# A change to a kernel

A Trainium2 kernel in raw Bass. Each change is traced through the code before it is run; then its result is given, and at the end why.

## The kernel

This version passes the check below. Parts that the changes do not touch are left out, as marked.

~~~python
import concourse.bass as bass
import numpy as np
from concourse import mybir
from contextlib import ExitStack
F32 = mybir.dt.float32
BF16 = mybir.dt.bfloat16
F16 = mybir.dt.float16
I32 = mybir.dt.int32
U32 = mybir.dt.uint32
ALU = mybir.AluOpType
ACT = mybir.ActivationFunctionType
AX = mybir.AxisListType
B, CH, IMG = 8, 3, 64
S, D = 256, 192
T = B * S
P = 128
NT = T // P
DC = D // 2
GP = 16
EMB = 64
H = 12
# ... lines 22 to 24 left out
E, FF = 8, 768
FC = FF // P
# ... lines 27 to 30 left out
class Chain:
    def __init__(self, eng, sem, turn=None, each=0):
        self.eng, self.sem, self.n, self.turn, self.each = eng, sem, 0, turn, each
    def link(self, ins):
        self.n += 1
        ins.then_inc(self.sem, 1)
        self.eng.wait_ge(self.sem, self.n if self.turn is None else self.turn * self.each + self.n)
    def end(self):
        assert self.n == self.each
class Core:
# ... lines 41 to 43 left out
        self.ident = self.sb("ident", [P, P], F32)
        self.ident16 = self.sb("ident16", [P, P], F16)
        self.identb = self.sb("identb", [P, P], BF16)
        self.scale = self.sb("scale", [P, 6], F32)
        self.unscale = self.sb("unscale", [P, 6], F32)
        self.peaks = self.sb("peaks", [P, 6, E], F32)
        self.peak = self.sb("peak", [P, 6], F32)
    def sb(self, name, shape, dt=F32, ctx=None):
        return (ctx or self.ctx).enter_context(self.nc.sbuf_tensor(name, shape, dt))
    def ps(self, name, shape, dt=F32, ctx=None):
        return (ctx or self.ctx).enter_context(self.nc.psum_tensor(name, shape, dt))
    def sem(self, name):
        self.sems.append(self.nc.alloc_semaphore(name))
        return self.sems[-1]
    def reuse_semaphores(self):
        self.nc.clear_and_free_semaphores(self.sems)
        self.sems = []
        self.nc.all_engine_barrier()
MATRICES = ("m0_w1", "m0_w2", "m1_w1", "m1_w2", "sh_w1", "sh_w2")
class Weigher:
    def __init__(self, c, a, tag, first, last, ctx, buffers=3):
        self.c, self.a, self.first, self.last = c, a, first, last
        self.pieces = [(m + down, e) for m in range(first, last, 2)
                       for e in range(a[MATRICES[m]].shape[0]) for down in range(2)]
# ... lines 68 to 75 left out
    def load(self, sp):
        for n in range(len(self.pieces)):
            if n >= 3:
                sp.wait_ge(self.weighed, n - 2)
            dst, src, _ = self.piece(n)
            sp.dma_start(dst, src).then_inc(self.staged[n % 3], 16)
    def weigh(self, dve, n):
        src, _, out = self.piece(n)
        dve.wait_ge(self.staged[n % 3], 16 * (n // 3 + 1))
        self.c.nc.vector.tensor_reduce(out, src, AX.X, ALU.max, apply_absolute_value=True)\
            .then_inc(self.weighed, 1)
# ... lines 87 to 91 left out
    def load_turn(self, sp, i):
        for q in range(4):
            if not isinstance(i, int) or i > 0:
                sp.wait_ge(self.weighed, i * 4 + q - 3)
            dst, src, _ = self.in_turn(i, q)
            sp.dma_start(dst, src).then_inc(self.staged[q], 16)
    def weigh_turn(self, dve, i, q):
        src, _, out = self.in_turn(i, q)
# ... lines 100 to 102 left out
    def offer(self, dve):
        m = slice(self.first, self.last)
        dve.wait_ge(self.weighed, len(self.pieces))
        self.c.nc.vector.tensor_reduce(self.c.peak[:, m], self.c.peaks[:, m, :], AX.X, ALU.max)\
# ... lines 107 to 112 left out
    def scales(self, dve, link):
        m, v = slice(self.first, self.last), self.c.nc.vector
        scale, unscale = self.c.scale[:, m], self.c.unscale[:, m]
        dve.wait_ge(self.reduced, 1)
        link(v.tensor_scalar(scale, scale, 2.0 ** -60, None, ALU.max))
# ... lines 118 to 125 stand in the diff
        idx2 = c.sb("idx2", [P, 2], I32, s)
        g0 = c.sb("g0", [P, 2, GP, B * CH], F32, s)
        g1 = c.sb("g1", [P, 8, B * 12], F32, s)
        g2 = c.sb("g2", [P, 2, B * 48], F32, s)
# ... lines 130 to 177 stand in the diff
                pool.memset(zero[:], 0.0).then_inc(zeroed, 1)
                pool.wait_ge(indexed, 48)
                for j in range(8):
# ... lines 181 to 185 left out
                for half in range(2):
                    for j in range(GP):
                        pool.indirect_dma_start(g0[:, half, j, :], None, a["p0"], bass.IndirectOffsetOnAxis(
                            ap=idx0[:, half, j:j + 1], axis=0)).then_inc(gathered0[half], 16)
# ... lines 190 to 196 stand in the diff
                        b = 4 * n + k
                        last = nc.tensor.transpose(pt[0:DC, n, k * P:(k + 1) * P], r1[:, b, :], c.ident[:])
                    last.then_inc(turned, 1)
                pe.wait_ge(ordered, 2)
                for n in range(2):
                    for k in range(4):
# ... lines 203 to 263 stand in the diff
                nc.vector.tensor_copy(r1[:].rearrange("p b (j f) -> p b j f", j=8),
                                      g1[:].rearrange("p j (b f) -> p b j f", b=B)).then_inc(ordered, 1)
# ... lines 266 to 309 stand in the diff
        pt = c.ps(f"{tag}_pt", [DC, 4, 512], F32, s)
        chain, spread, rooted, normed, turned, kept = (
            c.sem(f"{tag}_{n}") for n in ("chain", "spread", "rooted", "normed", "turned", "kept"))
        with nc.Block() as block:
# ... lines 314 to 322 stand in the diff
                nc.vector.tensor_scalar(rs[:], mv[:, :, 1], EPS, None, ALU.add).then_inc(spread, 1)
                dve.wait_ge(rooted, 1)
                steps.link(nc.vector.reciprocal(rs[:], sd[:]))
                for t in range(NT):
                    nc.vector.tensor_scalar(xn[:, t, :], c.h[:, t, :], mv[:, t, 0:1], rs[:, t:t + 1],
                                            ALU.subtract, ALU.mult).then_inc(normed, 1)
            @block.tensor
            def _(pe):
                for g in range(NT // 2):
                    pe.wait_ge(normed, 2 * g + 2)
                    if g >= 4:
                        pe.wait_ge(kept, g - 3)
                    for k in range(2):
                        for j in range(2):
                            last = nc.tensor.transpose(
                                pt[:, g % 4, k * S + j * P:k * S + (j + 1) * P],
                                xn[:, 2 * g + j, k * DC:(k + 1) * DC], c.ident[:])
# ... lines 340 to 346 stand in the diff
                    act.wait_ge(turned, g + 1)
                    act.activation(xnT[:, :, g * S:(g + 1) * S],
# ... lines 349 to 361 stand in the diff
             "i_s", "s_a", "i_a", "u_c", "s_c", "f_c", "u_y", "s_y", "f_y", "s_x", "i_x", "s_r", "i_r")
    with ExitStack() as s:
        xnT = c.sb("a0_xnT", [DC, 2, T], F32, s)
# ... lines 365 to 369 left out
        col = {n: sc[:, i:i + 1] for i, n in enumerate(names)}
        def scale_of(link, v, true_max, scale):
            link(v.tensor_scalar(scale, true_max, 1e-8, 1.0 / QMAX, ALU.max, ALU.mult))
# ... lines 373 to 379 stand in the diff
            magic = c.sb("a0_magic", [P, 1], F32, s1)
            win = c.sb("a0_win", [DC, 2, 3 * D], F32, s1)
            wof = c.sb("a0_wof", [DC, 2, D], F32, s1)
            qk = c.sb("a0_qk", [DC, 4, T], F32, s1)
            vf = c.sb("a0_vf", [P, NT, D], F32, s1)
            qki = c.sb("a0_qki", [DC, 4, T], BF16, s1)
            mx = c.sb("a0_mx", [P, 24], F32, s1)
            pq = c.ps("a0_pq", [P, 4, 512], F32, s1)
            loaded, chain, peaked, reduced, weighed, multiplied, kept, rounded, stored, xhigh, xlow, fixed, lifted = (
                c.sem(f"a0p_{n}") for n in ("loaded", "chain", "peaked", "reduced", "weighed", "multiplied", "kept",
                                            "rounded", "stored", "xhigh", "xlow", "fixed", "lifted"))
            with nc.Block() as block:
                @block.sync
                def _(sp):
                    sp.dma_start(win[:], a["w_in"]).then_inc(loaded, 16)
                    sp.dma_start(wof[:], a["w_out"]).then_inc(loaded, 16)
                    for m in range(4):
                        sp.wait_ge(rounded, m + 1)
                        sp.dma_start(scratch["qk"].rearrange("(m p) t -> m p t", p=DC)[m], qki[:, m, :])\
                          .then_inc(stored, 16)
                    sp.wait_ge(stored, 64)
                @block.gpsimd
                def _(pool):
                    pool.wait_ge(peaked, 1)
                    pool.partition_all_reduce(peak[:], top[:], P, RABS).then_inc(reduced, 1)
                    pool.wait_ge(peaked, 2)
                    pool.partition_all_reduce(peak[:, 2:5], top[:, 2:5], P, RABS).then_inc(reduced, 1)
                @block.tensor
                def _(pe):
                    pe.wait_ge(weighed, 1)
                    for g in range(24):
                        if g >= 4:
                            pe.wait_ge(kept, g - 3)
# ... lines 413 to 431 left out
                def _(act):
                    for n in range(4):
                        act.activation(xs[:, 0, :, n * 512:(n + 1) * 512], xnT[:, :, n * 512:(n + 1) * 512],
                                       ACT.Copy, scale=XS).then_inc(xhigh, 1)
                    for g in range(24):
                        act.wait_ge(multiplied, g + 1)
                        if g < 16:
                            act.activation(qk[:, g // 4, (g % 4) * 512:(g % 4 + 1) * 512], pq[0:DC, g % 4, :],
                                           ACT.Copy, scale=1.0 / XS).then_inc(kept, 1)
                        else:
                            t = 2 * (g - 16)
                            act.activation(vf[:, t:t + 2, :],
                                           pq[:, g % 4, 0:2 * D].rearrange("p (j d) -> p j d", j=2), ACT.Copy,
                                           scale=1.0 / XS).then_inc(kept, 1)
# ... lines 446 to 449 left out
                    act.activation(vf[:], vf[:], ACT.Identity, bias=magic[:], scale=col["f_v"]).then_inc(lifted, 1)
                @block.vector
                def _(dve):
# ... lines 453 to 458 left out
                    dve.wait_ge(loaded, 32)
# ... lines 460 to 506 left out
        with ExitStack() as s1:
# ... lines 508 to 511 left out
            half = c.sb("a0_half", [P, 1], F32, s1)
            ctx0 = c.sb("a0_ctx", [P, NT, D], F32, s1)
            with ExitStack() as s2:
# ... lines 515 to 545 left out
                loaded = (c.sem("a0m_loaded0"), c.sem("a0m_loaded1"))
# ... lines 547 to 551 left out
                    def _(sp):
                        load_heads(sp, loaded, scored)
                    @block.tensor
                    def _(pe):
                        score(pe, loaded, scored, read)
                    @block.gpsimd
                    def _(pool):
                        pool.wait_ge(peaked, 1)
                        pool.partition_all_reduce(peak[:, 5:6], top[:, 5:6], P, RMAX).then_inc(reduced, 1)
# ... lines 561 to 582 left out
                loaded = (c.sem("a0s_loaded0"), c.sem("a0s_loaded1"))
                read = (c.sem("a0s_read0"), c.sem("a0s_read1"))
                xrounded = c.sem("a0s_xrounded")
                summed = (c.sem("a0s_summed0"), c.sem("a0s_summed1"))
                scored, folded, maxed, biased = (
# ... lines 588 to 592 left out
                with nc.Block() as block:
                    @block.gpsimd
                    def _(pool):
                        nc.gpsimd.tensor_scalar(xnT[:], xnT[:], col["i_x"][0:DC], MAGIC, ALU.mult, ALU.add)\
                          .then_inc(xrounded, 1)
                        pool.wait_ge(xrounded, 1)
                        nc.gpsimd.tensor_scalar(xnT[:], xnT[:], MAGIC, col["s_x"][0:DC], ALU.subtract, ALU.mult)\
                          .then_inc(xrounded, 1)
                        pool.wait_ge(xrounded, 2)
                    @block.sync
                    def _(sp):
                        load_heads(sp, loaded, scored)
                    @block.tensor
                    def _(pe):
                        score(pe, loaded, scored, read)
                    @block.scalar
                    def _(act):
                        scale = act.alloc_register("a0_scale")
                        act.reg_load(scale, col["s_s"][0:1, :].bitcast(I32))
                        def exps(i, n):
                            act.wait_ge(biased, i * 12 + n + 1)
                            act.wait_ge(summed[n % 2], i * 6 + n // 2)
                            for r in range(4):
                                last = act.activation(
                                    ex[:, n % 2, r], v16p[:, bass.ds(i * 12 + n, 1), r, :], ACT.Exp,
                                    bias=nbp[:, bass.ds(i * 12 + n, 1), r], scale=scale,
# ... lines 619 to 664 left out
            NR = 6
            with ExitStack() as s2:
# ... lines 667 to 671 left out
                with ExitStack() as s3:
                    pr = c.ps("a0_pr", [NR * H, 2, 8, P], BF16, s3)
                    chain, peaked, reduced, scaled, logged, split, turned, kept, loaded = (
# ... lines 675 to 678 left out
                        def _(sp):
                            sp.dma_start(sel[:], a["sel6"]).then_inc(loaded, 16)
                            sp.wait_ge(loaded, 16)
                        @block.gpsimd
                        def _(pool):
                            pool.wait_ge(peaked, 1)
                            pool.partition_all_reduce(peak[:, 6:7], top[:, 6:7], P, RMAX).then_inc(reduced, 1)
                        @block.scalar
                        def _(act):
                            act.wait_ge(scaled, 1)
                            act.activation(lg[:], rc[:], ACT.Ln, scale=col["i_a"]).then_inc(logged, 1)
# ... lines 690 to 714 left out
                        def _(pe):
                            pe.wait_ge(split, 1)
                            for n in range(2):
                                for k in range(8):
                                    t = 8 * n + k
                                    last = nc.tensor.transpose(
                                        pr[:, n, k, :], parts[:, t // 2, t % 2].rearrange("p r h -> p (r h)"),
                                        c.identb[:])
                                last.then_inc(turned, 1)
# ... lines 724 to 728 left out
                pt = c.ps("a0_pt", [P, 3, 2, 2, S], F32, s2)
                pc = c.ps("a0_pc", [P, 2, 512], F32, s2)
                shifted = c.sem("a0c_shifted")
                raised, rounded, mixed = ([c.sem(f"a0c_{n}{j}") for j in range(3)]
# ... lines 733 to 735 left out
                weigher = Weigher(c, a, "a0w", 2, 4, s2, buffers=4)
                link_sem = c.sem("a0c_chain")
                with nc.Block() as block:
                    @block.sync
                    def _(sp):
                        weigher.load_turn(sp, 0)
                        with sp.Fori(1, B // 2) as i:
                            weigher.load_turn(sp, i)
                    @block.tensor
                    def _(pe):
                        def shift(i, n):
                            j = n % 3
                            pe.wait_ge(raised[j], i * 4 + n // 3)
                            for k in range(2):
                                h = 2 * (n % 6) + k
                                row = rows[:, bass.ds(i * 2 + n // 6, 1), :].to_broadcast([NR * H, 2, S])
# ... lines 752 to 788 left out
                    def _(pool):
                        pool.wait_ge(peaked, 1)
                        pool.partition_all_reduce(peak[:, 0:1], top[:, 0:1], P, RMAX).then_inc(reduced, 1)
                        weigher.reduce(pool)
                    @block.scalar
                    def _(act):
                        def turn(i):
                            for n in range(12):
                                j = n % 3
                                act.wait_ge(shifted, i * 12 + n + 1)
                                act.wait_ge(rounded[j], i * 4 + n // 3)
                                act.activation(e[:, j], pt[:, j], ACT.Exp, scale=col["s_s"]).then_inc(raised[j], 1)
                        turn(0)
                        with act.Fori(1, B // 2) as i:
                            turn(i)
# ... lines 804 to 839 left out
            with ExitStack() as s2:
# ... lines 841 to 847 left out
                st = c.sb("a0_st", [DC, 2, 4, 6], F32, s2)
# ... lines 849 to 853 left out
                chain, peaked, reduced, rounded, turned, kept, multiplied, ykept, spread, rooted, rdone, back, added = (
# ... lines 855 to 858 left out
                    def _(pool):
                        for n in range(2):
                            pool.wait_ge(peaked, n + 1)
                            pool.partition_all_reduce(peak[:, 0:2], top[:, 0:2], P, RMAX).then_inc(reduced, 1)
# ... lines 863 to 971 left out
def experts(c, a, scratch, layer, load_next=None, next_count=0):
# ... lines 973 to 982 left out
    W = 2 * FF
    with ExitStack() as s:
        xT = c.sb(f"{L}_xT", [P, 3, T], F16, s)
        w1 = c.sb(f"{L}_w1", [P, 2, E * W], F16, s)
        w2 = c.sb(f"{L}_w2", [P, 2, E * FC * D], F16, s)
# ... lines 988 to 996 left out
        with ExitStack() as s1:
            stage = c.sb(f"{L}_stage", [P, 4, W], F32, s1)
            xn = c.sb(f"{L}_xn", [P, NT, D], F32, s1)
# ... lines 1000 to 1009 left out
            st = c.sb(f"{L}_st", [P, NT, 6], F32, s1)
# ... lines 1011 to 1029 left out
            half = c.sb(f"{L}_half", [P, 2 * NT], F32, s1)
# ... lines 1031 to 1046 left out
            high, low, loaded = (c.sem(f"{L}_{n}") for n in ("high", "low", "loaded"))
# ... lines 1048 to 1052 left out
            consts = [(rw[:], f"{L}_rw"), (iota[:], "iota"), (tri[:], "tri"), (one[:], "one"),
# ... lines 1054 to 1345 left out
                def _(sp):
                    sp.dma_start(h_d[0:T].rearrange("(t p) d -> p t d", p=P), c.h[:]).then_inc(based, 16)
                    sp.wait_ge(based, 16)
                    if load_next:
                        load_next(sp, ahead)
                        sp.wait_ge(ahead, next_count)
# ... lines 1352 to 1518 left out
def shared_expert(c, a, xT, gT):
# ... lines 1520 to 1525 left out
    with ExitStack() as s:
        stage = c.sb("sh_stage", [P, 2, 2 * FF], F32, s)
        w1 = c.sb("sh_w1", [P, 2, 2 * FF], F16, s)
        w2 = c.sb("sh_w2", [P, 2, FC * D], F16, s)
# ... lines 1530 to 1535 left out
        py = c.ps("sh_py", [P, 4, 512], F32, s)
        loaded = [c.sem(f"sh_loaded{i}") for i in range(4)]
        whigh, wlow, united, upped, acted, hhigh, hlow, downed, added = (
            c.sem(f"sh_{n}") for n in ("whigh", "wlow", "united", "upped", "acted", "hhigh", "hlow", "downed", "added"))
        matrices = ((stage[:, 0, :], w1, c.scale[:, 4:5]), (stage[:, 1, 0:FC * D], w2, c.scale[:, 5:6]))
        with nc.Block() as block:
            @block.sync
            def _(sp):
                for i, (dst, src) in enumerate(((matrices[0][0], a["sh_w1"][0]), (matrices[1][0], a["sh_w2"][0]),
                                                (bb[:], a["sh_bb"]), (b1[:], a["sh_b1"]))):
                    sp.dma_start(dst, src).then_inc(loaded[i], 16)
            @block.tensor
            def _(pe):
                def up(n):
# ... lines 1550 to 1643 left out
def attention1(c, a, scratch, weights):
# ... lines 1645 to 1653 left out
    with ExitStack() as s:
# ... lines 1655 to 1659 left out
        with ExitStack() as s1:
            qs = c.sb("a1_qs", [P, GROUPS, T], F16, s1)
            ks = c.sb("a1_ks", [P, GROUPS, T], F16, s1)
            with ExitStack() as s2:
                st = c.sb("a1_st", [P, NT, 6], F32, s2)
# ... lines 1665 to 1667 left out
                xn = c.sb("a1_xn", [P, NT, D], F32, s2)
# ... lines 1669 to 1673 left out
                pt = c.ps("a1_pt", [P, 4, 512], F32, s2)
# ... lines 1675 to 1682 left out
                weigher = Weigher(c, a, "a1w", 4, 6, s2)
# ... lines 1684 to 1693 left out
                with nc.Block() as block:
                    @block.sync
                    def _(sp):
                        for i in range(4):
                            sp.dma_start(c.h[:, 4 * i:4 * i + 4, :],
                                         h_d[512 * i:512 * (i + 1)].rearrange("(t p) d -> p t d", p=P))\
                              .then_inc(back[i], 16)
                        weigher.load(sp)
# ... lines 1702 to 1784 left out
                    def _(act):
# ... lines 1786 to 1802 left out
                        def take(i):
                            for z in range(EACH):
                                n = i * EACH + z
                                act.wait_ge(multiplied, n + 1)
                                if z < 2 * GROUPS:
# ... lines 1808 to 1810 left out
                                    act.activation(him[:, u % 3, :], pq[:, n % 4, :], ACT.Identity,
                                                   bias=rowc[:, 2 + r:3 + r], scale=rowc[:, r:r + 1])\
# ... lines 1813 to 1906 left out
            with ExitStack() as s2:
# ... lines 1908 to 1920 left out
                        def _(pool):
                            g = nc.gpsimd
                            link = Chain(pool, valued).link
                            for r in range(PARTS):
                                part = vp[:, :, :, r * HD1:(r + 1) * HD1]
                                link(g.tensor_copy(part, vv[:]))
                                if r < PARTS - 1:
                                    link(g.tensor_tensor(vv[:], vv[:], part, ALU.subtract))
# ... lines 1929 to 1956 left out
                with ExitStack() as s3:
                    pr = c.ps("a1_pr", [PARTS * H, 2, 8, P], F16, s3)
                    chain, split, turned, kept, sent = (
# ... lines 1960 to 1978 left out
                        def _(pe):
                            pe.wait_ge(split, 1)
                            for n in range(2):
                                for k in range(8):
                                    t = 8 * n + k
                                    last = nc.tensor.transpose(
                                        pr[:, n, k, :], parts[:, t // 2, t % 2].rearrange("p j r g -> p (j r g)"),
                                        c.ident16[:])
                                last.then_inc(turned, 1)
                        @block.sync
                        def _(sp):
                            sp.wait_ge(kept, 2)
                            for j in range(4):
                                for r in range(PARTS):
                                    n = (j * PARTS + r) * GROUPS
                                    sp.dma_start(qs[32 * j + KS + r:32 * j + KS + r + 1, :, :], rows[n:n + GROUPS, :])\
                                      .then_inc(sent, 16)
                            sp.wait_ge(sent, 16 * 4 * PARTS)
# ... lines 1997 to 2006 left out
                scored, summed, inverted = (c.sem(f"a1c_{n}") for n in ("scored", "summed", "inverted"))
                raised, taken, high = ((c.sem(f"a1c_{n}0"), c.sem(f"a1c_{n}1")) for n in ("raised", "taken", "high"))
                mixed, lowered = ([c.sem(f"a1c_{n}{b}") for b in range(4)] for n in ("mixed", "lowered"))
                turns = B // 2
                with nc.Block() as block:
# ... lines 2012 to 2058 left out
                    def _(act):
                        def turn(i):
                            for n in range(8):
# ... lines 2062 to 2065 left out
                                if n % 4:
                                    act.wait_ge(raised[j], i * 4 + n // 2 + 1)
                                    act.wait_ge(mixed[n % 4], i * 2 + n // 4)
# ... lines 2069 to 2074 left out
                    def _(dve):
                        v = nc.vector
                        def split_high(i, n):
                            dve.wait_ge(raised[0], i * 4 + n // 2 + 1)
                            dve.wait_ge(mixed[n % 4], i * 2 + n // 4)
# ... lines 2080 to 2087 left out
                        def take(i, m):
                            j = m % 2
                            for b in range(2):
                                dve.wait_ge(mixed[2 * j + b], i * 2 + m // 2 + 1)
                            src = pc[:, j, 0:12 * VW].rearrange("p (t d) -> p t d", t=12)
                            v.tensor_reduce(vsum[:, j],
                                            src[:, :, 0:VW - 1].rearrange("p t (r d) -> p t d r", r=PARTS),
                                            AX.X, ALU.add).then_inc(summed, 1)
                            v.reciprocal(inv[:, j], src[:, :, VW - 1]).then_inc(inverted, 1)
                            dve.wait_ge(summed, i * 4 + m + 1)
                            dve.wait_ge(inverted, i * 4 + m + 1)
                            out = cx[:, bass.ds(i * 4 + 2 * (m // 2), 2), 6 * j:6 * j + 6, :]
                            v.tensor_tensor(out, vsum[:, j].rearrange("p (t h) d -> p t h d", t=2),
                                            inv[:, j].rearrange("p (t h) -> p t h", t=2).unsqueeze(3)
                                            .to_broadcast([P, 2, 6, HD1]), ALU.mult).then_inc(taken[j], 1)
# ... lines 2103 to 2118 left out
        with ExitStack() as s1:
            cT = c.sb("a1_cT", [DK + 1, T], F32, s1)
            pt = c.ps("a1_ptt", [P, 4, 512], F32, s1)
            py = c.ps("a1_py", [P, 4, 512], F32, s1)
            turned, kept, multiplied, added, oneset = (
                c.sem(f"a1o_{n}") for n in ("turned", "kept", "multiplied", "added", "oneset"))
            with nc.Block() as block:
                @block.gpsimd
                def _(pool):
                    pool.memset(cT[DK:DK + 1, :], 1.0).then_inc(oneset, 1)
                @block.tensor
                def _(pe):
                    for g in range(4):
# ... lines 2132 to 2135 left out
                        last.then_inc(turned, 1)
                    pe.wait_ge(oneset, 1)
                    for t in range(NT):
                        pe.wait_ge(kept, t // 4 + 1)
                        if t >= 4:
                            pe.wait_ge(added, t - 3)
# ... lines 2142 to 2144 left out
                def _(act):
                    for g in range(4):
                        act.wait_ge(turned, g + 1)
                        act.activation(cT[0:DK, g * 512:(g + 1) * 512], pt[0:DK, g, :], ACT.Copy).then_inc(kept, 1)
                @block.vector
                def _(dve):
                    for t in range(NT):
                        dve.wait_ge(multiplied, t + 1)
                        nc.vector.tensor_tensor(c.h[:, t, :], py[:, t % 4, 0:D], c.h[:, t, :], ALU.add)\
                          .then_inc(added, 1)
                    dve.wait_ge(added, NT)
def store_out(c, out, h_d):
    nc = c.nc
    stored = c.sem("out_stored")
    with nc.Block() as block:
        @block.sync
        def _(sp):
            sp.dma_start(out.rearrange("b s d -> (b s) d"), h_d[0:T]).then_inc(stored, 16)
            sp.wait_ge(stored, 16)
# ... lines 2164 to 2171 stand in the diff
            c.reuse_semaphores()
            attention1(c, a, scratch, weights)
        experts(c, a, scratch, 1)
        store_out(c, out, scratch["h"])
        c.reuse_semaphores()
def interpolation(n_in, n_out):
    pos = np.clip((np.arange(n_out, dtype=np.float32) + np.float32(0.5)) * np.float32(n_in / n_out)
                  - np.float32(0.5), 0, n_in - 1).astype(np.float32)
    low = np.floor(pos).astype(np.int32)
    high = np.minimum(low + 1, n_in - 1)
    w = pos - low
    m = np.zeros((n_in, n_out), np.float32)
    np.add.at(m, (low, np.arange(n_out)), 1.0 - w)
    np.add.at(m, (high, np.arange(n_out)), w)
    return m
def layout(i):
    bfloat16 = np.dtype("bfloat16")
    f = {}
    x = i["x"]
    f["p0"] = x.transpose(2, 3, 0, 1).reshape(4096, B * 3)
    f["p1"] = x.reshape(B, 3, 32, 2, 32, 2).transpose(2, 4, 0, 3, 5, 1).reshape(1024, B * 12)
    f["p2"] = x.reshape(B, 3, 16, 4, 16, 4).transpose(2, 4, 0, 3, 5, 1).reshape(256, B * 48)
# ... lines 2194 to 2208 stand in the diff
    f["w_in"] = i["L0_attn_w_in"].T.reshape(2, DC, 3 * D).transpose(1, 0, 2)
    f["w_out"] = i["L0_attn_w_out"].T.reshape(2, DC, D).transpose(1, 0, 2)
    f["sel6"] = np.broadcast_to(np.tile(np.eye(H), (6, 1))[:, :, None], (6 * H, H, P)).astype(bfloat16)
    def stacked(w):
        return np.concatenate([w[:, 0:P], np.concatenate([w[:, P:D], w[:, P:D]], 1)], 2)
# ... lines 2214 to 2220 left out
    f["sh_w1"] = stacked(i["L1_ffn_sW1"].T[None])
    f["sh_w2"] = by_row(i["L1_ffn_sW2"].T[None])
    f["sh_b1"] = i["L1_ffn_sb1"].reshape(FC, P).T
    f["sh_bb"] = np.concatenate([i["L1_ffn_b2"], i["L1_ffn_sb2"][None]], 0)
    for layer, name in enumerate(("L0_ffn_router_w", "L1_ffn_Wr")):
        f[f"m{layer}_rw"] = stacked(i[name].T[None])[0].reshape(P, 2, E)
    big, small = 2 * T // (2 * P), E - 1
    cols = 2 * big + small
    firsts = np.concatenate([np.arange(big), big + np.arange(small) // 2])
    seconds = np.concatenate([np.full(big, 99), small - 1 - np.arange(small)])
# ... lines 2231 to 2245 left out
    row = np.arange(P) % 32
# ... lines 2247 to 2252 left out
SCRATCH = {"qk": ((2 * D, T), BF16), "xn": ((T + 2 * P, 2 * D), F16), "h": ((T + 2 * P, D), F32)}
def kernel(**inputs):
# ... lines 2255 to 2260 left out
    scratch = {k: nc.dram_tensor(f"{k}_d", shape, dt).ap() for k, (shape, dt) in SCRATCH.items()}
# ... lines 2262 to 2265 left out
~~~

## The check

Each version is built for the chip and then run in the instruction-level simulator with its race detector on. The run must end, and the outputs must be finite and agree with the reference within bounds. A version can fail by a data race, a semaphore race, a deadlock, NaN or inf, wrong values, a read of memory that it has not written, or a refusal by the build. The simulator fills memory that was never written with NaN and refuses most reads of bytes that still belong to an earlier tile.

## Change 1, to the kernel above

~~~diff
--- before.py
+++ after.py
@@ -118,8 +118,9 @@
         link(v.tensor_scalar(unscale.bitcast(I32), scale.bitcast(I32), 0x7F800000, None, ALU.bitwise_and))
         link(v.tensor_scalar(unscale, unscale, 2.0 ** -14, None, ALU.mult))
         link(v.reciprocal(scale, unscale))
-def tokenise(c, a, scratch):
+def tokenise(c, a, scratch, st):
     nc = c.nc
+    Z = 97
     with ExitStack() as s:
         idx0 = c.sb("idx0", [P, 2, GP], I32, s)
         idx1 = c.sb("idx1", [P, 8], I32, s)
@@ -130,48 +131,53 @@
         r0 = c.sb("r0", [P, 2, B, GP * CH], F32, s)
         r1 = c.sb("r1", [P, B, 8 * 12], F32, s)
         r2 = c.sb("r2", [P, B, 2 * 48], F32, s)
-        f0 = c.sb("f0", [48, B, 2, P], F32, s)
+        f0 = c.sb("f0", [48, 2, B, P], F32, s)
         f1 = c.sb("f1", [DC, B, P], F32, s)
         f2 = c.sb("f2", [DC, B, P], F32, s)
-        w0 = c.sb("w0", [48, EMB], F32, s)
+        w0 = c.sb("w0", [EMB, 48], F32, s)
         w1 = c.sb("w1", [DC, 2, EMB], F32, s)
         w2 = c.sb("w2", [DC, 8, EMB], F32, s)
         wf = c.sb("wf", [EMB, 3, D], F32, s)
+        wz = c.sb("wz", [48, D], F32, s)
         zero = c.sb("zero", [P, D], F32, s)
         bl = c.sb("bl", [EMB, 3], F32, s)
-        bfb = c.sb("bfb", [P, D], F32, s)
-        up2 = c.sb("up2", [16, S], F32, s)
-        o0 = c.sb("o0", [2 * EMB, T], F32, s)
-        under = c.sb("under", [2 * EMB, B, D], F32, s)
+        bias = c.sb("bias", [Z, D], F32, s)
+        up = c.sb("up", [Z, S], F32, s)
         o1 = c.sb("o1", [EMB, B * 64], F32, s)
         o2 = c.sb("o2", [EMB, B * 16], F32, s)
-        z2 = c.sb("z2", [16, B, D], F32, s)
+        z = c.sb("z", [Z, B, D], F32, s)
         pt = c.ps("pt", [P, 4, 512], F32, s)
         po = c.ps("po", [P, 4, 512], F32, s)
         loaded, indexed, gathered1, gathered2 = (
             c.sem(n) for n in ("tok_loaded", "tok_indexed", "tok_gathered1", "tok_gathered2"))
         gathered0 = (c.sem("tok_gathered0a"), c.sem("tok_gathered0b"))
         ordered, zeroed, cleared = c.sem("tok_ordered"), c.sem("tok_zeroed"), c.sem("tok_cleared")
-        turned, kept, summed, biased, fused, added = (
-            c.sem(n) for n in ("tok_turned", "tok_kept", "tok_summed", "tok_biased", "tok_fused", "tok_added"))
+        turned, kept, summed, biased, mixed, zkept, based, hkept, fused, added = (
+            c.sem(n) for n in ("tok_turned", "tok_kept", "tok_summed", "tok_biased", "tok_mixed", "tok_zkept",
+                               "tok_based", "tok_hkept", "tok_fused", "tok_added"))
+        folded, wkept, brow, zset = (c.sem(f"tok_{n}") for n in ("folded", "wkept", "brow", "zset"))
         chain = c.sem("tok_chain")
         weigher = Weigher(c, a, "tokw", 0, 2, s)
+        consts = ((c.ident[:], "ident"), (w1[:], "W1"), (w2[:], "W2"), (wf[:], "Wf"), (bl[:], "bl"), (w0[:], "W0"),
+                  (up[:], "up"), (bias[Z - 1:Z, :], "bf"), (c.identb[:], "identb"), (c.ident16[:], "ident16"))
+        LOADS = 16 * len(consts)
+        tiles = c.h[:].rearrange("p (b a) d -> p a b d", a=2)
+        def pair(bank):
+            return bank[:, 0:2 * D].rearrange("p (j d) -> p j d", j=2)
         with nc.Block() as block:
             @block.sync
             def _(sp):
                 sp.dma_start(idx1[:], a["idx1"]).then_inc(indexed, 16)
                 sp.dma_start(idx2[:], a["idx2"]).then_inc(indexed, 16)
                 sp.dma_start(idx0[:], a["idx0"]).then_inc(indexed, 16)
-                for dst, name in ((c.ident[:], "ident"), (w0[:], "W0"), (w1[:], "W1"), (w2[:], "W2"),
-                                  (wf[:], "Wf"), (bl[:], "bl"), (bfb[:], "bf"), (o0[EMB:2 * EMB, :], "up1"),
-                                  (under[0:EMB], "Wf0"), (up2[:], "up2"), (c.identb[:], "identb"), (c.ident16[:], "ident16")):
+                for dst, name in consts:
                     sp.dma_start(dst, a[name]).then_inc(loaded, 16)
                 sp.wait_ge(zeroed, 1)
                 for name, zeros, width in (("xn", zero[:].bitcast(F16), 2 * D), ("h", zero[:], D)):
                     sp.dma_start(scratch[name][T:T + 2 * P].rearrange("(c p) d -> p c d", p=P),
                                  zeros.unsqueeze(1).to_broadcast([P, 2, width])).then_inc(cleared, 16)
                 weigher.load(sp)
-                sp.wait_ge(loaded, 16 * 12)
+                sp.wait_ge(loaded, LOADS)
                 sp.wait_ge(cleared, 32)
             @block.gpsimd
             def _(pool):
@@ -190,7 +196,10 @@
                 weigher.reduce(pool)
             @block.tensor
             def _(pe):
-                pe.wait_ge(loaded, 16 * 12)
+                pe.wait_ge(loaded, LOADS)
+                nc.tensor.matmul(po[0:48, 2, 0:D], w0[:], wf[:, 0, :], start=True, stop=True)
+                nc.tensor.matmul(po[Z - 1:Z, 3, 0:D], bl[:, 0:1], wf[:, 0, :], start=True, stop=True)\
+                  .then_inc(folded, 1)
                 pe.wait_ge(ordered, 1)
                 for n in range(2):
                     for k in range(4):
@@ -203,61 +212,88 @@
                         b = 4 * n + k
                         last = nc.tensor.transpose(pt[0:DC, 2 + n, k * P:(k + 1) * P], r2[:, b, :], c.ident[:])
                     last.then_inc(turned, 1)
-                pe.wait_ge(kept, 4)
+                pe.wait_ge(kept, 2)
                 for j in range(2):
                     last = nc.tensor.matmul(po[0:EMB, 0, :], w1[:, j, :], f1[:, :, j * 64:(j + 1) * 64],
                                             start=(j == 0), stop=(j == 1))
                 last.then_inc(summed, 1)
+                pe.wait_ge(kept, 4)
                 for j in range(8):
                     last = nc.tensor.matmul(po[0:EMB, 1, 0:P], w2[:, j, :], f2[:, :, j * 16:(j + 1) * 16],
                                             start=(j == 0), stop=(j == 7))
                 last.then_inc(summed, 1)
                 pe.wait_ge(biased, 2)
-                for b in range(B):
-                    if b >= 2:
-                        pe.wait_ge(biased, 2 + 2 * (b - 1))
-                    k = 2 * (b % 2)
-                    nc.tensor.matmul(pt[EMB:2 * EMB, k, 0:D], o1[:, b * 64:(b + 1) * 64], wf[:, 1, :],
-                                     start=True, stop=True).then_inc(summed, 1)
-                    nc.tensor.matmul(pt[0:16, k + 1, 0:D], o2[:, b * 16:(b + 1) * 16], wf[:, 2, :],
-                                     start=True, stop=True).then_inc(summed, 1)
-                pe.wait_ge(biased, 2 + 2 * B)
+                for m in range(4):
+                    for j in range(2):
+                        b = 2 * m + j
+                        nc.tensor.matmul(pt[0:EMB, m, j * D:(j + 1) * D], o1[:, b * 64:(b + 1) * 64], wf[:, 1, :],
+                                         start=True, stop=True)
+                        last = nc.tensor.matmul(pt[EMB:EMB + 16, m, j * D:(j + 1) * D], o2[:, b * 16:(b + 1) * 16],
+                                                wf[:, 2, :], start=True, stop=True)
+                    last.then_inc(mixed, 1)
+                pe.wait_ge(wkept, 1)
+                pe.wait_ge(brow, 1)
+                for n in range(8):
+                    half, m = n // 4, n % 4
+                    pe.wait_ge(zkept, m + 1)
+                    if n >= 4:
+                        pe.wait_ge(hkept, n - 3)
+                    for j in range(2):
+                        last = nc.tensor.matmul(po[:, m, j * D:(j + 1) * D], up[:, half * P:(half + 1) * P],
+                                                z[:, 2 * m + j, :], start=True, stop=True)
+                    last.then_inc(based, 1)
                 for half in range(2):
                     pe.wait_ge(ordered, 3 + half)
+                    if half:
+                        pe.wait_ge(kept, 6)
                     for m in range(2):
                         for k in range(4):
                             last = nc.tensor.transpose(pt[0:48, m, k * P:(k + 1) * P], r0[:, half, 4 * m + k, :],
                                                        c.ident[:])
                         last.then_inc(turned, 1)
-                    for m in range(2):
-                        pe.wait_ge(kept, 5 + 2 * half + m)
-                        nc.tensor.matmul(po[0:EMB, 2 * half + m, :], w0[:], f0[:, 4 * m:4 * m + 4, half, :],
-                                         start=True, stop=True).then_inc(summed, 1)
-                    for b in range(B):
-                        t, n = 2 * b + half, half * B + b
-                        pe.wait_ge(biased, 2 + 2 * B + 2 * half + 1 + b // 4)
-                        if n >= 2:
-                            pe.wait_ge(added, n - 1)
-                        k = 2 + n % 2
-                        nc.tensor.matmul(pt[:, k, 0:D], o0[:, t * P:(t + 1) * P], under[:, b, :],
-                                         start=True, stop=False)
-                        nc.tensor.matmul(pt[:, k, 0:D], up2[:, half * P:(half + 1) * P], z2[:, b, :],
-                                         start=False, stop=True).then_inc(fused, 1)
+                    for m in range(4):
+                        pe.wait_ge(kept, 5 + 2 * half + m // 2)
+                        if half:
+                            pe.wait_ge(added, m + 1)
+                        else:
+                            pe.wait_ge(hkept, m + 5)
+                        for j in range(2):
+                            last = nc.tensor.matmul(po[:, m, j * D:(j + 1) * D], f0[:, half, 2 * m + j, :], wz[:],
+                                                    start=True, stop=True)
+                        last.then_inc(fused, 1)
             @block.scalar
             def _(act):
+                act.wait_ge(folded, 1)
+                act.activation(wz[:], po[0:48, 2, 0:D], ACT.Copy).then_inc(wkept, 1)
                 for n, dst in enumerate((f1[:, 0:4, :], f1[:, 4:8, :], f2[:, 0:4, :], f2[:, 4:8, :])):
                     act.wait_ge(turned, n + 1)
                     act.activation(dst, pt[0:DC, n, :].rearrange("p (b t) -> p b t", b=4), ACT.Copy)\
                        .then_inc(kept, 1)
+                act.wait_ge(zset, 1)
+                for m in range(4):
+                    act.wait_ge(mixed, m + 1)
+                    act.activation(z[0:EMB + 16, 2 * m:2 * m + 2, :], pair(pt[0:EMB + 16, m]), ACT.Copy)\
+                       .then_inc(zkept, 1)
+                for n in range(8):
+                    half, m = n // 4, n % 4
+                    act.wait_ge(based, n + 1)
+                    act.activation(tiles[:, half, 2 * m:2 * m + 2, :], pair(po[:, m]), ACT.Copy).then_inc(hkept, 1)
                 for n in range(4):
                     half, m = n // 2, n % 2
                     act.wait_ge(turned, 5 + n)
-                    act.activation(f0[:, 4 * m:4 * m + 4, half, :],
+                    act.activation(f0[:, half, 4 * m:4 * m + 4, :],
                                    pt[0:48, m, :].rearrange("p (b t) -> p b t", b=4), ACT.Copy).then_inc(kept, 1)
             @block.vector
             def _(dve):
                 link = Chain(dve, chain).link
-                link(nc.vector.memset(c.peaks[:], 0.0))
+                link(nc.vector.memset(z[EMB:Z, :, :], 0.0))
+                nc.vector.memset(c.peaks[:], 0.0).then_inc(zset, 1)
+                dve.wait_ge(loaded, LOADS)
+                dve.wait_ge(folded, 1)
+                dve.wait_ge(zset, 1)
+                row = [1, B, D]
+                nc.vector.tensor_tensor(z[Z - 1:Z, :, :], po[Z - 1:Z, 3, 0:D].unsqueeze(1).to_broadcast(row),
+                                        bias[Z - 1:Z, :].unsqueeze(1).to_broadcast(row), ALU.add).then_inc(brow, 1)
                 for n in range(2):
                     weigher.weigh(dve, n)
                 dve.wait_ge(gathered1, 16 * 8)
@@ -266,44 +302,39 @@
                 dve.wait_ge(gathered2, 16 * 2)
                 nc.vector.tensor_copy(r2[:].rearrange("p b (j f) -> p b j f", j=2),
                                       g2[:].rearrange("p j (b f) -> p b j f", b=B)).then_inc(ordered, 1)
-                for n in range(2, 6):
+                for n in range(2, 5):
                     weigher.weigh(dve, n)
-                dve.wait_ge(loaded, 16 * 12)
                 dve.wait_ge(summed, 1)
                 nc.vector.tensor_scalar(o1[:], po[0:EMB, 0, :], bl[:, 1:2], None, ALU.add).then_inc(biased, 1)
                 dve.wait_ge(summed, 2)
                 nc.vector.tensor_scalar(o2[:], po[0:EMB, 1, 0:P], bl[:, 2:3], None, ALU.add).then_inc(biased, 1)
-                for b in range(B):
-                    k = 2 * (b % 2)
-                    dve.wait_ge(summed, 2 + 2 * b + 2)
-                    nc.vector.tensor_copy(under[EMB:2 * EMB, b, :], pt[EMB:2 * EMB, k, 0:D]).then_inc(biased, 1)
-                    nc.vector.tensor_copy(z2[:, b, :], pt[0:16, k + 1, 0:D]).then_inc(biased, 1)
-                for n in range(6, 9):
+                for n in range(5, 10):
                     weigher.weigh(dve, n)
-                left = list(range(9, len(weigher.pieces)))
+                left = list(range(10, len(weigher.pieces)))
                 for half in range(2):
                     dve.wait_ge(gathered0[half], 16 * GP)
                     nc.vector.tensor_copy(r0[:, half].rearrange("p b (j f) -> p b j f", j=GP),
                                           g0[:, half].rearrange("p j (b f) -> p b j f", b=B)).then_inc(ordered, 1)
-                    for m in range(2):
-                        dve.wait_ge(summed, 2 + 2 * B + 2 * half + m + 1)
-                        nc.vector.tensor_scalar(
-                            o0[0:EMB].rearrange("e (b a t) -> e b a t", b=B, a=2)[:, 4 * m:4 * m + 4, half, :],
-                            po[0:EMB, 2 * half + m, :].rearrange("e (b t) -> e b t", b=4), bl[:, 0:1], None,
-                            ALU.add).then_inc(biased, 1)
-                    for b in range(B):
-                        dve.wait_ge(fused, half * B + b + 1)
-                        nc.vector.tensor_tensor(c.h[:, 2 * b + half, :], pt[:, 2 + b % 2, 0:D], bfb[:], ALU.add)\
-                          .then_inc(added, 1)
-                        if (half, b % 2) in ((0, 1), (1, 0)) and len(left) > 0:
-                            weigher.weigh(dve, left.pop(0))
+                    if half == 0:
+                        for n in left[0:2]:
+                            weigher.weigh(dve, n)
+                    for m in range(4):
+                        n = 4 * half + m
+                        dve.wait_ge(fused, n + 1)
+                        nc.vector.tensor_tensor(tiles[:, half, 2 * m:2 * m + 2, :], pair(po[:, m]),
+                                                tiles[:, half, 2 * m:2 * m + 2, :], ALU.add).then_inc(added, 1)
+                        dve.wait_ge(added, n + 1)
+                        for j in range(2):
+                            t = 2 * (2 * m + j) + half
+                            nc.vector.bn_stats(st[:, t, :], c.h[:, t, :])
+                        if half == 0:
+                            weigher.weigh(dve, left[2 + m])
                 weigher.offer(dve)
                 weigher.scales(dve, link)
-                dve.wait_ge(added, NT)
-def layer_norm(c, tag, xnT, xn, beside={}):
+                dve.wait_ge(added, NT // 2)
+def layer_norm(c, tag, xnT, xn, st):
     nc = c.nc
     with ExitStack() as s:
-        st = c.sb(f"{tag}_st", [P, NT, 6], F32, s)
         mv = c.sb(f"{tag}_mv", [P, NT, 2], F32, s)
         sd = c.sb(f"{tag}_sd", [P, NT], F32, s)
         rs = c.sb(f"{tag}_rs", [P, NT], F32, s)
@@ -314,9 +345,6 @@
             @block.vector
             def _(dve):
                 steps = Chain(dve, chain)
-                for t in range(NT):
-                    last = nc.vector.bn_stats(st[:, t, :], c.h[:, t, :])
-                steps.link(last)
                 for t in range(NT):
                     last = nc.vector.bn_aggr(mv[:, t, :], st[:, t, :])
                 steps.link(last)
@@ -340,7 +368,6 @@
                     last.then_inc(turned, 1)
             @block.scalar
             def _(act):
-                beside.get("act", lambda eng: None)(act)
                 act.wait_ge(spread, 1)
                 act.activation(sd[:], rs[:], ACT.Sqrt).then_inc(rooted, 1)
                 for g in range(NT // 2):
@@ -349,13 +376,7 @@
                                    pt[:, g % 4, :].rearrange("p (k t) -> p k t", k=2), ACT.Copy)\
                        .then_inc(kept, 1)
                 act.wait_ge(kept, NT // 2)
-            @block.gpsimd
-            def _(pool):
-                beside.get("pool", lambda eng: None)(pool)
-            @block.sync
-            def _(sp):
-                beside.get("sync", lambda eng: None)(sp)
-def attention0(c, a, scratch):
+def attention0(c, a, scratch, st):
     nc = c.nc
     RMAX, RABS = bass.bass_isa.ReduceOp.max, bass.bass_isa.ReduceOp.absmax
     names = ("s_w", "s_wo", "i_w", "i_wo", "s_q", "s_k", "s_v", "f_q", "f_k", "f_v", "u_s", "s_s", "f_s", "ns_s",
@@ -373,7 +394,7 @@
         with ExitStack() as s1:
             with ExitStack() as s2:
                 xn = c.sb("a0_xn", [P, NT, D], F32, s2)
-                layer_norm(c, "ln0", xnT, xn)
+                layer_norm(c, "ln0", xnT, xn, st)
             XS = 4096.0
             xs = c.sb("a0_xs", [DC, 2, 2, T], F16, s1)
             wi = c.sb("a0_wi", [DC, 2, 3 * D], F16, s1)
@@ -2164,8 +2185,11 @@
 def program(nc, a, out, scratch):
     with ExitStack() as ctx:
         c = Core(nc, ctx)
-        tokenise(c, a, scratch)
-        attention0(c, a, scratch)
+        with ExitStack() as held:
+            st = c.sb("ln0_st", [P, NT, 6], F32, held)
+            tokenise(c, a, scratch, st)
+            attention0(c, a, scratch, st)
+        c.reuse_semaphores()
         with ExitStack() as held:
             weights, load, count = attention1_weights(c, a, held)
             experts(c, a, scratch, 0, load, count)
@@ -2194,15 +2218,14 @@
     f["idx0"] = i["L0_tok_idx0"].reshape(2, P, GP).transpose(1, 0, 2)
     f["idx1"] = i["L0_tok_idx1"].reshape(64, 2, 8).transpose(1, 0, 2).reshape(P, 8)
     f["idx2"] = i["L0_tok_idx2"].reshape(16, 8, 2).transpose(1, 0, 2).reshape(P, 2)
-    f["W0"] = i["L0_tok_W0"].T
+    f["W0"] = i["L0_tok_W0"]
     f["W1"] = i["L0_tok_W1"].T.reshape(2, DC, EMB).transpose(1, 0, 2)
     f["W2"] = i["L0_tok_W2"].T.reshape(8, DC, EMB).transpose(1, 0, 2)
     f["Wf"] = i["L0_tok_Wf"].T.reshape(3, EMB, D).transpose(1, 0, 2)
     f["bl"] = np.stack([i["L0_tok_b0"], i["L0_tok_b1"], i["L0_tok_b2"]], 1)
-    f["bf"] = np.broadcast_to(i["L0_tok_bf"], (P, D))
-    f["up1"] = np.tile(interpolation(64, S), (1, B))
-    f["Wf0"] = np.broadcast_to(f["Wf"][:, 0:1, :], (EMB, B, D))
-    f["up2"] = interpolation(16, S)
+    f["bf"] = i["L0_tok_bf"][None]
+    f["up"] = np.concatenate([interpolation(64, S), interpolation(16, S), np.zeros((16, S), np.float32),
+                              np.ones((1, S), np.float32)], 0)
     f["ident"] = np.eye(P, dtype=np.float32)
     f["identb"] = np.eye(P, dtype=bfloat16)
     f["ident16"] = np.eye(P, dtype=np.float16)
~~~

### Trace

1. The diff, hunk by hunk.
 - `tokenise` gains `st` and `Z = 97`. `f0` becomes [48,2,B,P] and `w0` becomes [64,48]. `wz`, `bias`, `up` and `z` are added; `bfb`, `up2`, `o0`, `under` and `z2` go.
 - New semaphores: mixed, zkept, based, hkept, folded, wkept, brow, zset. `LOADS` is 160 for ten DMAs.
 - PE, ACT and DVE of tokenise are rewritten over `pt` banks 0-3 and `po` banks 0-3. `bn_stats` moves into tokenise.
 - `layer_norm` loses `beside`, its own `st` and two engine bodies.
 - `program` holds `st` over tokenise and attention0, then calls `c.reuse_semaphores()`.
 - `layout` makes `W0`, `bf` and `up`, and drops `up1`, `Wf0` and `up2`.

2. Algebra. The old form was (W0 p + b0)·Wf0 + up1·(o1·Wf1) + up2·(o2·Wf2) + bf. The matmul of `w0[:]` [64,48] with `wf[:, 0, :]` gives wz[c,d] = sum over e of W0[e,c]Wf0[e,d]. With `f0[:, half, b, :]` as lhsT [48,128] it yields pᵀW0ᵀWf0. `bl[:, 0:1]` against the same `wf` gives b0·Wf0, and `bias[Z - 1:Z, :]` adds bf. `up` has 64+16+16+1 = 97 rows. Rows 0-63 meet o1's product, 64-79 meet o2's, 80-95 are zero and row 96 is ones. The terms agree.

3. Is every row of `z` written before the K=97 matmul? `memset(z[EMB:Z, :, :], 0.0)` covers rows 64-96 for all b, and ACT writes `z[0:EMB + 16, 2 * m:2 * m + 2, :]`, rows 0-79. The DVE add writes row 96. The memset is linked, and the peaks memset that raises `zset` issues after that wait, so ACT's `act.wait_ge(zset, 1)` follows the z memset. DVE also waits zset before writing row 96. PE waits `brow` 1 and `zkept` m+1; z[:, 2m+j] is exactly ACT's group m. Nothing is read unwritten, and `up` arrives under `loaded`.

4. Operand placement. Outputs start at partitions 0, 64 (16 rows) and 96 (one row); the Trainium skill's TensorE page lists 0/32/64/96 as column starts. lhsT and rhs all start at 0, so no different row tiles meet in one bank. Column tiles 0 and 64 may share bank m. Each bank gets 2·192 = 384 fp32 columns, below 512. The `brow` add takes one PSUM input and one SBUF input, both on partition 96, within the one-PSUM-input rule. The DVE writes to c.h take one PSUM and one SBUF input.

5. Does a second `start=True` in the same bank harm the first half? In `po[:, m, j * D:(j + 1) * D]`, j=1 clears bits over the bank but not data, as the PSUM page states. Neither half accumulates later, so j=0's values survive. This closes by that rule.

6. `po` reuse.
 - Banks 2 and 3 are first written by the fold; `folded` is on the later matmul, and matmuls complete in order. ACT reads bank 2 (`wkept`), DVE reads bank 3 (`brow`); PE waits both before `based`.
 - Banks 0 and 1 are read for o1 and o2; PE waits `biased` 2 before mixed and so before based.
 - based n=4 writes bank 0 after hkept 1; n=7 writes bank 3 after hkept 4.
 - The fused half 0, m=0 waits hkept 5, the evacuation of n=4; m=3 waits hkept 8. Half 1, m=0 waits added 1, and m=3 waits added 4. Every reader of the bank is covered.

7. `pt` reuse. Transposes fill banks 0-3; ACT raises kept 1-4. The first sum now waits only `kept` 2, which covers f1 alone, and that is all it reads; the second waits 4 for f2. mixed m writes bank m after kept 4. The half 0 transposes use banks 0 and 1; PE already waited zkept 4 at n=3. Half 1 waits `kept` 6, which is f0 half 0 read out. turned runs 5,6,7,8, matching ACT's `5 + n`. The f0 wait `5 + 2 * half + m // 2` gives 5,5,6,6 then 7,7,8,8, and blocks 2m, 2m+1 lie in groups m//2. Consistent.

8. c.h. ACT writes `tiles[:, half, 2m:2m+2]` and DVE adds in place. DVE does not wait hkept itself. For half 0, m=0, PE waited hkept 5 ahead of fused 1, which includes hkept 1. For half 1, PE had waited hkept 8 during half 0, so fused 5 implies it. Order passes through PE. View t = 2b + half matches the old index.

9. Could the engines lock? At the head DVE waits loaded and folded; PE needs only loaded for the fold. ACT does wz first, also on folded. DVE weighs 0,1, then 2-4, 5-9, 10,11, and 12-15: 16 pieces (m0_w1 and m0_w2, 8 experts). SP needs weighed n-2 for piece n; DVE takes them in order. PE reaches `ordered` 3 after based, which needs only ACT and brow. DVE half 0 needs fused 1-4, and PE's half 0 never waits on DVE beyond ordered 3. PE half 1 waits ordered 4, posted after DVE's half 0. `added` ends at 8 = NT//2. No cycle.

10. `bn_stats(st[:, t, :], c.h[:, t, :])` carries no increment. Its input is ordered by `dve.wait_ge(added, n + 1)`. Is its output visible to `bn_aggr` in the next block? The Vector page warns that same-engine read-after-write needs a semaphore. After the last bn_stats come `offer` and `scales`, whose linked Vector instructions are waited on by DVE. ScalarE/VectorE queues are strict FIFO, so a later Vector completion, waited on, places the stats before it; the `steps.link(last)` form leans on the same fact over a loop. All 16 t are covered: even in half 0, odd in half 1. The gap closes on those links.

11. Lifetimes. `st` is 16·6·4 = 384 B, held through attention0 where it previously ended with layer_norm. Tokenise itself shrinks: `o0`, `under` and `z2` together are 20480 B and `z` is 6144 B. attention0's total cannot be formed from printed lines; growth is small. The name `ln0_st` occurs once now.

12. `reuse_semaphores` after attention0 clears every semaphore of tokenise and attention0, then barriers. In tokenise, the DMA counts are waited for: loaded 160, cleared 32, indexed 48, gathered by DVE, staged by weigh. The end of attention0's last block is left out, so whether each increment there is ordered with the clear is not shown; the same call already stands before attention1. experts allocates its own afterwards. The printed layer_norm caller passes no `beside`, so removing it strands no wait.

13. Weighing. Values, bank reuse, counts and lifetimes all close. The riskiest new access is DVE's in-place add on c.h written by ACT, closed by `pe.wait_ge(hkept, m + 5)` ahead of fused. Left over are the unseen space of attention0 and the earlier semaphore clear. The forecast is that the version passes.

Verdict before the run: it passes the check (chance of passing: 80 in 100).

### Result

The version passed the check. It also gave the right result on a Trainium2 chip.

## Why change 1 passed

A near version failed with a semaphore race:

~~~text
SemaphoreRace: SP (I-66) waits for semaphore $107 tok_zeroed >= 1, which can be met by Pool (I-101) (incremented it to 1) and also by DVE (I-413) (incremented it to 2): on hardware the wait may pass after either.
~~~

From that version to this one:

~~~diff
--- before.py
+++ after.py
@@ -156,5 +156,5 @@
             c.sem(n) for n in ("tok_turned", "tok_kept", "tok_summed", "tok_biased", "tok_mixed", "tok_zkept",
                                "tok_based", "tok_hkept", "tok_fused", "tok_added"))
-        folded, wkept, brow = c.sem("tok_folded"), c.sem("tok_wkept"), c.sem("tok_brow")
+        folded, wkept, brow, zset = (c.sem(f"tok_{n}") for n in ("folded", "wkept", "brow", "zset"))
         chain = c.sem("tok_chain")
         weigher = Weigher(c, a, "tokw", 0, 2, s)
@@ -270,5 +270,5 @@
                     act.activation(dst, pt[0:DC, n, :].rearrange("p (b t) -> p b t", b=4), ACT.Copy)\
                        .then_inc(kept, 1)
-                act.wait_ge(zeroed, 2)
+                act.wait_ge(zset, 1)
                 for m in range(4):
                     act.wait_ge(mixed, m + 1)
@@ -288,8 +288,8 @@
                 link = Chain(dve, chain).link
                 link(nc.vector.memset(z[EMB:Z, :, :], 0.0))
-                nc.vector.memset(c.peaks[:], 0.0).then_inc(zeroed, 1)
+                nc.vector.memset(c.peaks[:], 0.0).then_inc(zset, 1)
                 dve.wait_ge(loaded, LOADS)
                 dve.wait_ge(folded, 1)
-                dve.wait_ge(zeroed, 2)
+                dve.wait_ge(zset, 1)
                 row = [1, B, D]
                 nc.vector.tensor_tensor(z[Z - 1:Z, :, :], po[Z - 1:Z, 3, 0:D].unsqueeze(1).to_broadcast(row),
~~~

The near version broke at the signal for the new hand-off between engines over `z`. DVE clears rows 64 to 96 with `link(nc.vector.memset(z[EMB:Z, :, :], 0.0))`. ACT then overwrites rows 64 to 79 of that area, and DVE rewrites row 96. DVE already has the clear's completion from the link; ACT needs a signal of it, and that comes from `nc.vector.memset(c.peaks[:], 0.0).then_inc(zset, 1)`, which issues only after the linked wait. `zset` has one increment and two waits for 1, so each wait has a single possible source.

The near version put that increment on `zeroed`, which Pool already raises with `pool.memset(zero[:], 0.0).then_inc(zeroed, 1)`. SP waits `sp.wait_ge(zeroed, 1)` before it copies `zero` to scratch. The message names exactly this pair: Pool I-101 and DVE I-413 can each meet SP's wait. Had DVE come first, SP could have sent out `zero` before Pool had filled it. The rule is that an increment which a wait does not count, and which could satisfy it in place of one that it does count, must be ordered after that wait or after the increments that it counts; DVE's increment of `zeroed` was ordered after neither. The dedicated `zset` keeps it.

The other hand-offs hold by the printed counts: `wkept` and `brow` before `based`, `hkept` before `fused`, and `added` before the second half.

The trace in hindsight. The forecast was right. Step 3 decided it: it followed `zset` from the linked clear to both waits. It did not say that `zset` needs to be separate from `zeroed`, which is the point the near version missed. The pass settles for the checker the doubts left in steps 11 and 12, attention0's space and the clear after it, both of which rested on left-out lines; the chip run gave the right result too. Step 9's piece count of 16 used a left-out shape of `m0_w1`; `E, FF = 8, 768` supports it only as likely. Step 10's visibility of `bn_stats` rests on the strict FIFO of VectorE and the later linked waits, and the trace gave that reason.

To carry over. When a change adds a completion signal from a second engine, check that its semaphore has no existing wait that the new increment could satisfy in place of the intended one.
